# A change to a kernel

A Trainium2 kernel in raw Bass. Each change is traced through the code before it is run; then its result is given, and at the end why.

## The inputs

From the reference program:

~~~python
kernel_name = 'mk_sandwich_d1_jaxref_r4_b998a3'
~~~

The reference program's inputs, by name, type and shape:

~~~text
L0_attn_x: float32 [2, 2048, 256]
L0_attn_in_proj_W: float32 [2048, 256]
L0_attn_in_proj_b: float32 [2048]
L0_attn_conv_w: float32 [512, 4]
L0_attn_conv_b: float32 [512]
L0_attn_dyn_W: float32 [96, 512]
L0_attn_dyn_b: float32 [96]
L0_attn_dt_c: float32 [32]
L0_attn_selB_W: float32 [64, 512]
L0_attn_selC_W: float32 [64, 512]
L0_attn_seldt_W: float32 [32, 512]
L0_attn_beta_W: float32 [32, 512]
L0_attn_beta_b: float32 [32]
L0_attn_rg_W: float32 [32, 512]
L0_attn_rg_b: float32 [32]
L0_attn_ug_W: float32 [32, 512]
L0_attn_ug_b: float32 [32]
L0_attn_Q_W: float32 [1024, 512]
L0_attn_out_W: float32 [256, 512]
L0_attn_D: float32 [512]
L0_attn_rms_w: float32 [256]
L0_attn_gn_w: float32 [512]
L0_attn_gn_b: float32 [512]
L0_ffn_Wr: float32 [256, 8]
L0_ffn_W1: float32 [8, 256, 1024]
L0_ffn_b1: float32 [8, 1024]
L0_ffn_W2: float32 [8, 1024, 256]
L0_ffn_b2: float32 [8, 256]
~~~

## The kernel

This version passes the check below. Parts that the changes do not touch are left out, as marked.

~~~python
from contextlib import ExitStack
import concourse.bass as bass
from concourse import mybir
F32 = mybir.dt.float32
U32 = mybir.dt.uint32
ALU = mybir.AluOpType
ACT = mybir.ActivationFunctionType
AX = mybir.AxisListType
P = 128
B, S, DM, DI, H, HD = 2, 2048, 256, 512, 32, 16
L = S // P
KM, KI = DM // P, DI // P
NCH = S // 512
NSM = 11
E, FF = 8, 1024
FT = FF // P
NV = KI * NCH
NF = NCH * 2 * FT
C_CW, C_CB, C_BV, C_BZ, C_D, C_GW, C_GB, C_RMS = 0, 16, 20, 24, 28, 32, 36, 40
NCOL = 42
def build(nc, x, wv, wz, wk, wq, wsm, wo, cols, bk_row, bsm_row, dtc_row, rope, ident_d, group_d,
          wr, w1, b1, w2, b2, out):
    with ExitStack() as ctx:
        def sb(name, shape, dt=F32):
            return ctx.enter_context(nc.sbuf_tensor(name, shape, dt))
        def sem(name):
            return ctx.enter_context(nc.semaphore(name))
        kap = sb("kap", [P, L * 1024])
        uT = sb("uT", [P, KI * S])
        xnT = sb("xnT", [P, KM, S])
        wshare = sb("wshare", [P, 4096])
        wz_s = sb("wz_s", [P, KM, DI])
        wk_s = sb("wk_s", [P, KM, 2, DI])
        wo_s = sb("wo_s", [P, KI, DM])
        coef = sb("coef", [P, 11 * 512])
        work = sb("work", [P, 7680])
        col = sb("col", [P, NCOL])
        bk_s = sb("bk_s", [1, 2 * DI])
        bsm_s = sb("bsm_s", [P, NSM * H])
        dtc_s = sb("dtc_s", [P, H])
        ident = sb("ident", [P, P])
        group = sb("group", [P, P])
        onerow = sb("onerow", [1, P])
        endf = sb("endf", [P, 12 * H])
        small = sb("small", [P, 576])
        wr_s = sb("wr_s", [P, KM, E])
        idx = sb("idx", [1, 8], U32)
        ps = ctx.enter_context(nc.psum_tensor("ps", [P, 8, 512], F32))
        kap4 = kap[:].rearrange("p (j i n) -> p j i n", j=L, i=2)
        VB = 19 * P
        vbuf = [kap[:, i * VB:(i + 1) * VB].rearrange("p (j c) -> p j c", c=P) for i in range(2)]
        cacc = [work[:, i * S:(i + 1) * S] for i in range(2)]
        sall = kap[:, 2 * VB + 2 * S:2 * VB + 2 * S + L * NSM * H].rearrange(
            "p (j q h) -> p q j h", j=L, q=NSM)
        sall_j = kap[:, 2 * VB + 2 * S:2 * VB + 2 * S + L * NSM * H].rearrange("p (j n) -> p j n", j=L)
        uT3 = uT[:].rearrange("p (g t) -> p g t", g=KI)
        x_c = coef[:, 0:L * DM].rearrange("p (j d) -> p j d", j=L)
        wv_s = wshare[:, 0:KM * DI].rearrange("p (k n) -> p k n", k=KM)
        wsm_s = wshare[:, KM * DI:KM * DI + KI * NSM * H].rearrange("p (k n) -> p k n", k=KI)
        wq_s = wshare[:, :].rearrange("p (k i n) -> p k i n", k=KI, i=2)
        w1_s = uT[:, 0:4096].rearrange("p (e k n) -> p e k n", e=2, k=KM)
        w2_s = uT[:, 4096:8192].rearrange("p (e f n) -> p e f n", e=2, f=FT)
        cf = coef[:].rearrange("p (q j h) -> p q j h", q=11, j=L)
        G_, H_, RHO, CV, CVS = 0, 4, 8, 9, 10
        r_tok = kap4[:, :, 1, 0:DM]
        x1_tok = kap4[:, :, 0, 0:DM]
        PSt = work[:, 0:3072].rearrange("p (a c n) -> p a c n", a=2, c=3)
        tmp = work[:, 3072:7680]
        mt = work[:, 0:3072].rearrange("p (c o g i) -> p c o g i", o=2, g=KI, i=3)
        st6 = small[:, 0:96].rearrange("p (j s) -> p j s", s=6)
        mv = small[:, 96:128].rearrange("p (j s) -> p j s", s=2)
        mean1, rs1 = small[:, 128:144], small[:, 144:160]
        t0, t1, t2 = small[:, 160:176], small[:, 176:192], small[:, 192:208]
        gst6 = small[:, 208:304].rearrange("p (g n s) -> p g n s", g=KI, n=NCH)
        gmv = small[:, 304:312].rearrange("p (g s) -> p g s", s=2)
        gq = small[:, 312:320].rearrange("p (g s) -> p g s", s=2)
# ... lines 77 to 88 left out
        xr_loaded = sem("xr_loaded")
        wa_loaded = sem("wa_loaded")
        wq_loaded = sem("wq_loaded")
        ex_loaded = sem("ex_loaded")
        out_first = sem("out_first")
        out_last = sem("out_last")
        xc_ready = sem("xc_ready")
        xt_ready = sem("xt_ready")
        xt_done = sem("xt_done")
        v_ready = sem("v_ready")
        v_done = sem("v_done")
        conv_done = sem("conv_done")
        u_ready = sem("u_ready")
        sm_ready = sem("sm_ready")
        sm_done = sem("sm_done")
# ... lines 104 to 146 left out
        vec_chain = sem("vec_chain")
        act_chain = sem("act_chain")
        def ybuf(j):
            return tmp[:, 4096:4608] if j % 2 else work[:, 2560:3072]
        def szb(i):
            return work[:, (i % 2) * 512:(i % 2 + 1) * 512]
        def y2(n):
            return work[:, 2048 + (n % 2) * 2048:2048 + (n % 2 + 1) * 2048].rearrange("p (g t) -> p g t", g=KI)
        def hbuf(i):
            return work[:, (i % 4) * 512:(i % 4 + 1) * 512]
        def HS(n):
            return work[:, n * 512:(n + 1) * 512].rearrange("p (j h) -> p j h", j=L)
        block = ctx.enter_context(nc.Block())
        @block.sync
        def _(sp):
            def load(dst, src):
                sp.dma_start(dst, src).then_inc(consts_loaded, 16)
            def load_x(b):
                if b > 0:
                    sp.wait_ge(x2_ready, b * L)
                sp.dma_start(x_c, x[b].rearrange("(c j) d -> c j d", j=L)).then_inc(x_loaded, 16)
            def load_wa(b):
                if b > 0:
                    sp.wait_ge(kq_ready, b * 2 * L)
                sp.dma_start(wv_s, wv.rearrange("(k p) n -> p k n", p=P)).then_inc(wa_loaded, 16)
                sp.dma_start(wsm_s, wsm.rearrange("(k p) n -> p k n", p=P)).then_inc(wa_loaded, 16)
            load_x(0)
            load(ident[:], ident_d[:])
# ... lines 175 to 184 left out
            for b in range(B):
                if b > 0:
                    sp.wait_ge(f_ready, b * L)
                sp.dma_start(HS(14), rope[:]).then_inc(rope_loaded, 16)
                sp.wait_ge(sm_ready, b * L + L)
                sp.dma_start(wq_s, wq.rearrange("(k p) i n -> p k i n", p=P)).then_inc(wq_loaded, 16)
                sp.wait_ge(y_ready, b * L + L)
# ... lines 192 to 203 left out
                if b + 1 < B:
                    load_x(b + 1)
                    load_wa(b + 1)
                for n in range(NCH):
                    sp.wait_ge(out_ready, b * NCH + n + 1)
                    sp.dma_start(out[b].rearrange("(c j) d -> c j d", j=L)[:, 4 * n:4 * n + 4], x1_tok[:, 4 * n:4 * n + 4]
                                 ).then_inc(out_first if n < 2 else out_last, 16)
            sp.wait_ge(out_first, 32 * B)
            sp.wait_ge(out_last, 32 * B)
        @block.tensor
        def _(pe):
            mm, tr = nc.tensor.matmul, nc.tensor.transpose
            def normed_x(b):
                if b > 0:
                    pe.wait_ge(f_used, b * L)
                for j in range(L):
                    pe.wait_ge(xc_ready, b * L + j + 1)
                    if j >= 2:
                        pe.wait_ge(xt_done, b * L + j - 1)
                    for k in range(KM):
                        t = tr(ps[:, 4 + j % 2, k * P:(k + 1) * P], x_c[:, j, k * P:(k + 1) * P], ident[:])
                    t.then_inc(xt_ready, 1)
            def values(b):
                pe.wait_ge(wa_loaded, b * 32 + 32)
                pe.wait_ge(xt_done, b * L + L)
                for i in range(KI * NCH):
                    g, n = i // NCH, i % NCH
                    if i >= 4:
                        pe.wait_ge(v_done, b * NV + i - 3)
                    for k in range(KM):
                        t = mm(ps[:, i % 4, :], wv_s[:, k, g * P:(g + 1) * P], xnT[:, k, n * 512:(n + 1) * 512],
                               start=(k == 0), stop=(k == KM - 1))
                    t.then_inc(v_ready, 1)
            def head_projections(b):
                pe.wait_ge(u_ready, b * KI + KI)
                for j in range(L):
                    if j >= 2:
                        pe.wait_ge(sm_done, b * L + j - 1)
                    for k in range(KI):
                        t = mm(ps[:, 6 + j % 2, 0:NSM * H], uT3[:, k, j * P:(j + 1) * P], wsm_s[:, k, :],
                               start=(k == 0), stop=(k == KI - 1))
                    t.then_inc(sm_ready, 1)
            def token_u(b, i, j):
                if i >= 2:
                    pe.wait_ge(ut_used, 2 * L * b + i - 1)
                for g in range(KI):
                    t = tr(ps[:, 4 + i % 2, g * P:(g + 1) * P], uT3[:, g, j * P:(j + 1) * P], ident[:])
                t.then_inc(ut_ready, 1)
            def keys(b):
                pe.wait_ge(v_done, b * NV + KI * NCH)
                for i in range(L):
                    j = L - 1 - i
                    if i >= 2:
                        pe.wait_ge(kq_used, 2 * L * b + i - 1)
                    for c in range(2):
                        o = ps[:, 2 * (i % 2) + c, :]
                        for k in range(KM):
                            mm(o, xnT[:, k, j * P:(j + 1) * P], wk_s[:, k, c, :], start=(k == 0), stop=False)
                        t = mm(o, onerow[:], bk_s[:, c * DI:(c + 1) * DI], start=False, stop=True)
                    t.then_inc(kq_ready, 1)
                    token_u(b, i, j)
            def turn_ends(b):
                pe.wait_ge(kq_used, 2 * L * b + L)
                pe.wait_ge(ut_used, 2 * L * b + L)
                for o in range(2):
                    pe.wait_ge(end_ready, b * 2 + o + 1)
                    for c in range(3):
                        for g in range(KI):
                            t = tr(ps[:, 3 * o + c, g * P:(g + 1) * P],
                                   tmp[:, 3072 + c * 512 + g * P:3072 + c * 512 + (g + 1) * P], ident[:])
                    t.then_inc(end_turned, 1)
            def turn_starts(b):
                pe.wait_ge(scan_done, b + 1)
                hist = tmp[:, 0:129 * 12].rearrange("p (c g i) -> p i g c", g=KI, i=3)
                for o in range(2):
                    for g in range(KI):
                        t = tr(ps[:, 6 + o, g * P:(g + 1) * P], hist[:, o, g, 0:P], ident[:])
                t.then_inc(start_ready, 1)
            def turn_y(b, j):
                pe.wait_ge(y_ready, b * L + j + 1)
                if j >= 2:
                    pe.wait_ge(yt_done, b * L + j - 1)
                else:
                    pe.wait_ge(start_used, b + 1)
                for g in range(KI):
                    t = tr(ps[:, 6 + j % 2, g * P:(g + 1) * P], ybuf(j)[:, g * P:(g + 1) * P], ident[:])
                t.then_inc(yt_ready, 1)
            def queries(b):
                pe.wait_ge(wq_loaded, b * 16 + 16)
                pe.wait_ge(mt_ready, b * 2 + 2)
                for j in range(L):
                    token_u(b, L + j, j)
                    if j >= 2:
                        pe.wait_ge(kq_used, 2 * L * b + L + j - 1)
                    for c in range(2):
                        for k in range(KI):
                            t = mm(ps[:, 2 * (j % 2) + c, :], uT3[:, k, j * P:(j + 1) * P], wq_s[:, k, c, :],
                                   start=(k == 0), stop=(k == KI - 1))
                    t.then_inc(kq_ready, 1)
                    if j == 0:
                        turn_starts(b)
                    if j >= 2:
                        turn_y(b, j - 2)
                turn_y(b, L - 2)
                turn_y(b, L - 1)
            def group_sums(b):
                pe.wait_ge(yt_done, b * L + L)
                pe.wait_ge(gq_ready, b + 1)
                mm(ps[:, 6, 0:8], group[:], gq.rearrange("p g s -> p (g s)"),
                   start=True, stop=True).then_inc(gsum_ready, 1)
            def gates_and_output(b):
                pe.wait_ge(kq_used, 2 * L * b + 2 * L)
                pe.wait_ge(ut_used, 2 * L * b + 2 * L)
                def z(n):
                    for g in range(KI):
                        i = n * KI + g
                        if i >= 4:
                            pe.wait_ge(sz_ready, b * NV + i - 3)
                        for k in range(KM):
                            t = mm(ps[:, i % 4, :], wz_s[:, k, g * P:(g + 1) * P],
                                   xnT[:, k, n * 512:(n + 1) * 512], start=(k == 0), stop=(k == KM - 1))
                        t.then_inc(z_ready, 1)
                z(0)
                for n in range(NCH):
                    if n + 1 < NCH:
                        z(n + 1)
                    pe.wait_ge(y2_ready, b * NV + (n + 1) * KI)
                    for q in range(4):
                        j = 4 * n + q
# ... lines 333 to 338 left out
            def turn_x2(b):
                for j in range(L):
                    pe.wait_ge(x2_ready, b * L + j + 1)
                    if j >= 2:
                        pe.wait_ge(x2t_done, b * L + j - 1)
                    for k in range(KM):
                        t = tr(ps[:, 6 + j % 2, k * P:(k + 1) * P], r_tok[:, j, k * P:(k + 1) * P], ident[:])
                    t.then_inc(x2t_ready, 1)
            def router(b):
                pe.wait_ge(x2t_done, b * L + L)
                pe.wait_ge(pooled_ready, b + 1)
                for k in range(KM):
                    t = mm(ps[0:1, 6, 0:E], pooled[:, k:k + 1], wr_s[:, k, :], start=(k == 0), stop=(k == KM - 1))
                t.then_inc(logit_ready, 1)
                pe.wait_ge(wrow_ready, b + 1)
                mm(ps[:, 7, 0:2], onerow[:], wrow[:, 0:2], start=True, stop=True).then_inc(wb_ready, 1)
            def experts(b):
                pe.wait_ge(ex_loaded, b * 128 + 128)
                pe.wait_ge(w2s_ready, b + 1)
                def up(n, f):
                    i = n * 2 * FT + f
                    if i >= 4:
                        pe.wait_ge(h_done, b * NF + i - 3)
                    for k in range(KM):
                        t = mm(ps[:, i % 4, :], w1_s[:, f // FT, k, (f % FT) * P:(f % FT + 1) * P],
                               xnT[:, k, n * 512:(n + 1) * 512], start=(k == 0), stop=(k == KM - 1))
                    t.then_inc(h_ready, 1)
                def down(n, f):
                    i = n * 2 * FT + f
                    pe.wait_ge(h_done, b * NF + i + 1)
                    for q in range(4):
                        if f == 0 and n > 0:
                            pe.wait_ge(f_used, b * L + 4 * (n - 1) + q + 1)
                        t = mm(ps[:, 4 + q, 0:DM], hbuf(i)[:, q * P:(q + 1) * P], w2_s[:, f // FT, f % FT, :],
                               start=(f == 0), stop=(f == 2 * FT - 1))
                        if f == 2 * FT - 1:
                            t.then_inc(f_ready, 1)
                for i in range(NCH * 2 * FT + 2):
                    if i < NCH * 2 * FT:
                        up(i // (2 * FT), i % (2 * FT))
                    if i >= 2:
                        down((i - 2) // (2 * FT), (i - 2) % (2 * FT))
            pe.wait_ge(consts_loaded, 16 * 10)
            pe.wait_ge(const_ready, 1)
            for b in range(B):
                normed_x(b)
                values(b)
                head_projections(b)
                keys(b)
                turn_ends(b)
                queries(b)
                group_sums(b)
                gates_and_output(b)
                turn_x2(b)
                router(b)
                experts(b)
        @block.scalar
        def _(act):
            n_chain = [0]
            af = nc.scalar.activation
            def link(ins):
                n_chain[0] += 1
                ins.then_inc(act_chain, 1)
                act.wait_ge(act_chain, n_chain[0])
            def root(b, k, dst, src, eps):
                act.wait_ge(st_vec, b * 7 + k)
                af(dst, src, ACT.Sqrt, bias=eps).then_inc(st_act, 1)
            def x_roots(b):
                for k, (src, eps) in enumerate(((mv[:, :, 1], eps5), (t0, eps6))):
                    act.wait_ge(x_asked, b * 2 + k + 1)
                    af(t1, src, ACT.Sqrt, bias=eps).then_inc(x_rooted, 1)
            def normed_x(b):
                for j in range(L):
                    act.wait_ge(xt_ready, b * L + j + 1)
                    for k in range(KM):
                        t = af(xnT[:, k, j * P:(j + 1) * P], ps[:, 4 + j % 2, k * P:(k + 1) * P], ACT.Copy,
                               scale=col[:, C_RMS + k:C_RMS + k + 1])
                    t.then_inc(xt_done, 1)
            def values_and_u(b):
                if b > 0:
                    act.wait_ge(out_first, 32 * b)
                for g in range(KI + 1):
                    if g < KI:
                        if g >= 2:
                            act.wait_ge(conv_done, b * KI + g - 1)
                        for n in range(NCH):
                            i = g * NCH + n
                            act.wait_ge(v_ready, b * NV + i + 1)
                            af(vbuf[g % 2][:, 3 + 4 * n:7 + 4 * n, :],
                               ps[:, i % 4, :].rearrange("p (j c) -> p j c", c=P),
                               ACT.Identity, bias=col[:, C_BV + g:C_BV + g + 1]).then_inc(v_done, 1)
                    if g >= 1:
                        act.wait_ge(conv_done, b * KI + g)
                        af(uT3[:, g - 1, :], cacc[(g - 1) % 2], ACT.Silu).then_inc(u_ready, 1)
            def heads(b):
                act.wait_ge(hd_vec, b * 5 + 1)
                for t, src in ((HS(0), sall[:, 0]), (HS(1), sall[:, 3]), (sp_t, dtc_s[:])):
                    link(af(t, src, ACT.Abs))
                    link(af(t, t, ACT.Exp, scale=-1.0))
                    af(t, t, ACT.Ln, bias=one_c).then_inc(hd_act, 1)
                af(sall[:, 8:11], sall[:, 8:11], ACT.Sigmoid).then_inc(hd_act, 1)
                act.wait_ge(hd_vec, b * 5 + 2)
                af(HS(4), HS(3), ACT.Abs).then_inc(hd_act, 1)
                act.wait_ge(hd_vec, b * 5 + 3)
                af(HS(9), HS(9), ACT.Ln).then_inc(hd_act, 1)
                act.wait_ge(hd_vec, b * 5 + 4)
                af(HS(9), HS(9), ACT.Tanh, scale=0.5).then_inc(hd_act, 1)
                act.wait_ge(hd_vec, b * 5 + 5)
                af(work[:, 12 * 512:15 * 512], work[:, 9 * 512:12 * 512], ACT.Sqrt).then_inc(hd_act, 1)
            def passes(b):
                act.wait_ge(end_turned, b * 2 + 2)
                for o in range(2):
                    for i in range(3):
                        t = af(mt[:, :, o, :, i].rearrange("p c g -> p g c"),
                               ps[:, 3 * o + i, :].rearrange("p (g c) -> p g c", g=KI), ACT.Copy)
                    t.then_inc(mt_ready, 1)
                for j in range(L):
                    act.wait_ge(yt_ready, b * L + j + 1)
                    af(kap4[:, j, 0, :], ps[:, 6 + j % 2, :], ACT.Copy).then_inc(yt_done, 1)
            def gates_and_norms(b):
                root(b, 1, gt, gt, eps5)
                for i in range(KI * NCH):
                    g = i % KI
                    act.wait_ge(z_ready, b * NV + i + 1)
                    if i >= 2:
                        act.wait_ge(y2_ready, b * NV + i - 1)
                    af(szb(i), ps[:, i % 4, :], ACT.Silu, bias=col[:, C_BZ + g:C_BZ + g + 1]
                       ).then_inc(sz_ready, 1)
                root(b, 2, t1, mv[:, :, 1], eps5)
                root(b, 3, t1, mv[:, :, 1], eps5)
                for j in range(L):
                    act.wait_ge(x2t_ready, b * L + j + 1)
                    for k in range(KM):
                        t = af(xnT[:, k, j * P:(j + 1) * P], ps[:, 6 + j % 2, k * P:(k + 1) * P], ACT.Identity,
                               accum_out=pool_j[:, k, j:j + 1])
                    t.then_inc(x2t_done, 1)
            def chunk_root(b, n):
                root(b, 4 + n, t1[:, 4 * n:4 * n + 4], mv[:, 4 * n:4 * n + 4, 1], eps5)
            def experts(b):
                act.wait_ge(idx_cady, b + 1)
                af(wrow[:, 2:3], wrow[:, 3:4], ACT.Exp).then_inc(st_act, 1)
                if b + 1 < B:
                    x_roots(b + 1)
                act.wait_ge(ex_loaded, b * 128 + 128)
                for i in range(NCH * 2 * FT):
                    f = i % (2 * FT)
                    act.wait_ge(h_ready, b * NF + i + 1)
                    af(hbuf(i), ps[:, i % 4, :], ACT.Gelu, bias=b1_s[:, f // FT, f % FT:f % FT + 1]
                       ).then_inc(h_done, 1)
                    if i >= 2 * FT and f == 5:
                        chunk_root(b, i // (2 * FT) - 1)
                chunk_root(b, NCH - 1)
            act.wait_ge(consts_loaded, 16 * 10)
            act.wait_ge(const_ready, 1)
            x_roots(0)
            for b in range(B):
# ... lines 495 to 501 left out
        def _(dve):
            n_chain = [0]
            v = nc.vector
            def link(ins):
                n_chain[0] += 1
                ins.then_inc(vec_chain, 1)
                dve.wait_ge(vec_chain, n_chain[0])
            def step(ins):
                n_chain[0] += 1
                ins.then_inc(vec_chain, 1)
                dve.wait_ge(vec_chain, n_chain[0] - 1)
            tt, tsc = v.tensor_tensor, v.tensor_scalar
            def stt(o, a, s1, c, op0, op1):
                return v.scalar_tensor_tensor(out=o, in0=a, scalar=s1, in1=c, op0=op0, op1=op1)
            MUL, ADD, SUB, MAX = ALU.mult, ALU.add, ALU.subtract, ALU.max
            def stats(js, src):
                for j in js:
                    step(v.bn_stats(st6[:, j, :], src[:, j, :]))
                dve.wait_ge(vec_chain, n_chain[0])
                for j in js:
                    step(v.bn_aggr(mv[:, j, :], st6[:, j, :]))
                dve.wait_ge(vec_chain, n_chain[0])
            def inverse_std(b, k):
                v.tensor_copy(m2, mv[:, :, 0]).then_inc(st_vec, 1)
                dve.wait_ge(st_vec, b * 7 + k)
                dve.wait_ge(st_act, b * 8 + k)
                link(v.reciprocal(rs2, t1))
            def normed_x(b):
                dve.wait_ge(x_loaded, b * 16 + 16)
                stats(range(L), x_c)
                v.tensor_copy(mean1, mv[:, :, 0]).then_inc(x_asked, 1)
                dve.wait_ge(x_asked, b * 2 + 1)
                dve.wait_ge(x_rooted, b * 2 + 1)
                link(v.reciprocal(rs1, t1))
                link(tt(t0, rs1, rs1, MUL))
                tt(t0, t0, mv[:, :, 1], MUL).then_inc(x_asked, 1)
                dve.wait_ge(x_asked, b * 2 + 2)
                dve.wait_ge(x_rooted, b * 2 + 2)
                link(v.reciprocal(t2, t1))
                link(tt(t2, t2, rs1, MUL))
                for j in range(L):
                    tsc(x_c[:, j, :], x_c[:, j, :], mean1[:, j:j + 1], t2[:, j:j + 1], SUB, MUL).then_inc(xc_ready, 1)
                dve.wait_ge(xc_ready, b * L + L)
            def convolution(b):
                for g in range(KI):
                    dve.wait_ge(v_done, b * NV + (g + 1) * NCH)
                    V, acc = vbuf[g % 2], cacc[g % 2].rearrange("p (j c) -> p j c", c=P)
                    if g >= 2:
                        dve.wait_ge(u_ready, b * KI + g - 1)
                    link(v.memset(V[:, 0:3, 0:1], 0.0))
                    link(v.tensor_copy(V[:, 0:3, 1:P], V[:, L:L + 3, 0:P - 1]))
                    w = lambda k: col[:, C_CW + 4 * g + k:C_CW + 4 * g + k + 1]
                    link(tsc(acc, V[:, 3:19, :], w(3), col[:, C_CB + g:C_CB + g + 1], MUL, ADD))
                    for k in (2, 1):
                        link(stt(acc, V[:, k:k + L, :], w(k), acc, MUL, ADD))
                    stt(acc, V[:, 0:L, :], w(0), acc, MUL, ADD).then_inc(conv_done, 1)
                    dve.wait_ge(conv_done, b * KI + g + 1)
            def heads(b):
                if b > 0:
                    dve.wait_ge(out_last, 32 * b)
                for j in range(L):
                    dve.wait_ge(sm_ready, b * L + j + 1)
                    tt(sall_j[:, j, :], ps[:, 6 + j % 2, 0:NSM * H], bsm_s[:], ADD).then_inc(sm_done, 1)
                    dve.wait_ge(sm_done, b * L + j + 1)
                tt(HS(2), sall[:, 1], sall[:, 2], ADD).then_inc(hd_vec, 1)
                dve.wait_ge(hd_vec, b * 5 + 1)
                dve.wait_ge(rope_loaded, b * 16 + 16)
                tt(HS(3), HS(2), HS(14), ADD).then_inc(hd_vec, 1)
                dve.wait_ge(hd_vec, b * 5 + 2)
                dve.wait_ge(hd_act, b * 8 + 3)
                link(stt(HS(0), sall[:, 0], 0.0, HS(0), MAX, ADD))
                link(stt(HS(1), sall[:, 3], 0.0, HS(1), MAX, ADD))
                link(stt(spc, dtc_s[:], 0.0, sp_t, MAX, ADD))
                dve.wait_ge(hd_act, b * 8 + 4)
                dve.wait_ge(hd_act, b * 8 + 5)
                link(stt(HS(5), HS(4), 1e-4, HS(0), ADD, ADD))
                link(v.reciprocal(HS(5), HS(5)))
                link(tt(HS(5), HS(5), spc.unsqueeze(1).to_broadcast([P, L, H]), MUL))
                link(tt(HS(5), HS(5), HS(1), ADD))
                link(stt(HS(6), HS(5), 0.5, HS(0), MUL, MUL))
                link(stt(HS(7), HS(5), 0.5, HS(3), MUL, MUL))
                link(tt(HS(8), HS(6), HS(6), MUL))
                link(tt(HS(2), HS(7), HS(7), MUL))
                link(tsc(HS(4), HS(6), 1.0, None, ADD))
                link(tt(HS(4), HS(4), HS(4), MUL))
                link(tt(HS(4), HS(4), HS(2), ADD))
                link(v.reciprocal(HS(4), HS(4)))
                link(tsc(HS(5), HS(6), -1.0, None, ADD))
                link(tt(HS(5), HS(5), HS(5), MUL))
                link(tt(HS(5), HS(5), HS(2), ADD))
                link(tt(HS(9), HS(5), HS(4), MUL))
                tsc(HS(9), HS(9), 1e-19, None, MAX).then_inc(hd_vec, 1)
                dve.wait_ge(hd_vec, b * 5 + 3)
                link(tt(HS(8), HS(8), HS(2), ADD))
                link(tsc(HS(8), HS(8), -1.0, 1.0, MUL, ADD))
                link(tt(HS(0), HS(8), HS(4), MUL))
                link(tsc(HS(0), HS(0), 1e-16, None, ADD))
                link(stt(HS(1), HS(7), 2.0, HS(4), MUL, MUL))
                link(tt(HS(10), HS(0), HS(0), MUL))
                link(tt(HS(3), HS(1), HS(1), MUL))
                link(tt(HS(10), HS(10), HS(3), ADD))
                link(v.tensor_copy(HS(11), sall[:, 8]))
                dve.wait_ge(hd_act, b * 8 + 6)
                tt(HS(9), HS(9), sall[:, 9], MUL).then_inc(hd_vec, 1)
                dve.wait_ge(hd_vec, b * 5 + 4)
                dve.wait_ge(hd_act, b * 8 + 7)
                link(tsc(HS(4), HS(9), -1.0, 1.0, MUL, ADD))
                link(v.reciprocal(HS(4), HS(4)))
                link(stt(HS(9), HS(9), -2.0, HS(4), MUL, MUL))
                tsc(HS(9), HS(9), 1e-6, None, MAX).then_inc(hd_vec, 1)
                dve.wait_ge(hd_vec, b * 5 + 5)
                dve.wait_ge(hd_act, b * 8 + 8)
# ... lines 614 to 630 left out
                for j in range(1, L):
# ... lines 632 to 636 left out
                    step(tt(HS(8)[:, L - 1 - j], HS(8)[:, L - j], rho[:, L - j], MUL))
                dve.wait_ge(vec_chain, n_chain[0])
                C, Sn = HS(6), HS(7)
                link(tt(cf[:, CVS], cf[:, CV], HS(8), MUL))
# ... lines 641 to 650 left out
                step(tt(cf[:, H_ + 3], C, sall[:, 7], MUL))
                dve.wait_ge(vec_chain, n_chain[0])
                ef = endf[:].rearrange("p (q c h) -> p q c h", q=4, c=3)
                link(v.tensor_copy(ef[:, 0, 2], C[:, L - 1]))
# ... lines 655 to 659 left out
            def by_head(ap, n):
                return ap.rearrange("p i (h d) -> p i h d", h=H) if n else ap.rearrange("p (h d) -> p h d", h=H)
            def wide(ap):
                return ap.unsqueeze(len(ap.shape)).to_broadcast([*ap.shape, HD])
            def pass_1(b):
                link(v.memset(work[:, 0:3072], 0.0))
                link(v.memset(PSt[:, 0, 0], 1.0))
                link(v.memset(PSt[:, 1, 1], 1.0))
                X = tmp[:, 0:2048].rearrange("p (a i n) -> p a i n", a=2, i=2)
                g = tmp[:, 2048:3072].rearrange("p (a n) -> p a n", a=2)
                vs = tmp[:, 3072:3584]
                T = tmp[:, 3584:4608].rearrange("p (a n) -> p a n", a=2)
                def key_product(i, c):
                    K = by_head(ps[:, 2 * (i % 2) + c, :], 0).unsqueeze(1).to_broadcast([P, 2, H, HD])
                    dst = T if c else kap4[:, L - 1 - i]
                    return tt(by_head(dst, 1), K, wide(cf[:, G_ + c:G_ + c + 3:2, L - 1 - i]), MUL)
                def P_times_k(i):
                    return tt(X, PSt[:, :, 0:2], kap4[:, L - 1 - i].unsqueeze(1).to_broadcast([P, 2, 2, DI]), MUL)
                dve.wait_ge(kq_ready, 2 * L * b + 1)
                link(key_product(0, 0))
                key_product(0, 1).then_inc(kq_used, 1)
                dve.wait_ge(kq_used, 2 * L * b + 1)
                link(tt(kap4[:, L - 1], kap4[:, L - 1], T, ADD))
                dve.wait_ge(kq_ready, 2 * L * b + 2)
                link(key_product(1, 0))
                link(P_times_k(0))
                for i in range(L):
                    j = L - 1 - i
                    if i >= 1:
                        step(tt(PSt[:, :, 2], PSt[:, :, 2], T, ADD))
                    step(tt(g, X[:, :, 0], X[:, :, 1], ADD))
                    dve.wait_ge(ut_ready, 2 * L * b + i + 1)
                    tt(by_head(vs, 0), by_head(ps[:, 4 + i % 2, :], 0), wide(cf[:, CVS, j]), MUL).then_inc(ut_used, 1)
                    dve.wait_ge(vec_chain, n_chain[0])
                    step(tt(X, g.unsqueeze(2).to_broadcast([P, 2, 2, DI]),
                            kap4[:, j].unsqueeze(1).to_broadcast([P, 2, 2, DI]), MUL))
                    dve.wait_ge(ut_used, 2 * L * b + i + 1)
                    if i + 1 < L:
                        key_product(i + 1, 1).then_inc(kq_used, 1)
                    dve.wait_ge(vec_chain, n_chain[0])
                    step(tt(PSt[:, :, 0:2], PSt[:, :, 0:2], X, SUB))
                    if i + 1 < L:
                        dve.wait_ge(kq_used, 2 * L * b + i + 2)
                        step(tt(kap4[:, j - 1], kap4[:, j - 1], T, ADD))
                    if i + 2 < L:
                        dve.wait_ge(kq_ready, 2 * L * b + i + 3)
                        step(key_product(i + 2, 0))
                    else:
                        dve.wait_ge(vec_chain, n_chain[0])
                    step(tt(T, g, vs.unsqueeze(1).to_broadcast([P, 2, DI]), MUL))
                    if i + 1 < L:
                        step(P_times_k(i + 1))
                dve.wait_ge(vec_chain, n_chain[0])
                link(tt(PSt[:, :, 2], PSt[:, :, 2], T, ADD))
            def chunk_scan(b):
                ef = endf[:].rearrange("p (o a c h) -> p o a c h", o=2, a=2, c=3)
                X = tmp[:, 0:3072].rearrange("p (a c n) -> p a c n", a=2, c=3)
                M = tmp[:, 3072:4608].rearrange("p (c n) -> p c n", c=3)
                for o in range(2):
                    for a in range(2):
                        link(tt(by_head(X[:, a], 1), by_head(PSt[:, a], 1), wide(ef[:, o, a]), MUL))
                    if o:
                        dve.wait_ge(end_turned, b * 2 + 1)
                    tt(M, X[:, 0], X[:, 1], ADD).then_inc(end_ready, 1)
                    dve.wait_ge(end_ready, b * 2 + o + 1)
                hist = tmp[:, 0:129 * 12].rearrange("p (c g i) -> p c g i", g=KI, i=3)
                flat = tmp[:, 0:129 * 12].rearrange("p (c n) -> p c n", n=12)
                prod = tmp[:, 1600:1624].rearrange("p (q o g i) -> p q o g i", q=2, o=2, g=2)
                maps2 = tmp[:, 1664:3200].rearrange("p (c o g i) -> p c o g i", o=2, g=KI, i=3)
                maps4 = tmp[:, 3200:3968].rearrange("p (c o g i) -> p c o g i", o=2, g=KI, i=3)
                link(v.memset(hist, 1.0))
                link(v.memset(hist[:, 0, :, 0:2], 0.0))
                dve.wait_ge(mt_ready, b * 2 + 2)
                for src, dst, n in ((mt, maps2, P // 2), (maps2, maps4, P // 4)):
                    X = [coef[:, a * 1024:a * 1024 + n * 12].rearrange("p (c g i) -> p c g i", g=KI, i=3)
                         for a in range(2)]
                    for o in range(2):
                        for a in range(2):
                            step(tt(X[a], src[:, 1::2, o, :, a:a + 1].to_broadcast([P, n, KI, 3]), src[:, 0::2, a], MUL))
                        dve.wait_ge(vec_chain, n_chain[0])
                        link(tt(dst[:, :, o], X[0], X[1], ADD))
                        link(tt(dst[:, :, o, :, 2], dst[:, :, o, :, 2], src[:, 1::2, o, :, 2], ADD))
                for c in range(P // 4 - 1):
                    for q in range(2):
                        step(tt(prod[:, q], maps4[:, c, :, 2 * q:2 * q + 2],
                                hist[:, 4 * c, 2 * q:2 * q + 2].unsqueeze(1).to_broadcast([P, 2, 2, 3]), MUL))
                    for q in range(2):
                        step(v.tensor_reduce(hist[:, 4 * c + 4, 2 * q:2 * q + 2, 0:2].rearrange("p g o -> p o g"),
                                             prod[:, q], AX.X, ADD))
                dve.wait_ge(vec_chain, n_chain[0])
                for src, d, n in ((maps2, 2, P // 4), (mt, 1, P // 2)):
                    X = coef[:, 0:n * 24].rearrange("p (c o n) -> p c o n", c=n, o=2)
                    for o in range(2):
                        step(tt(X[:, :, o], src[:, 0::2, o].rearrange("p c g i -> p c (g i)"),
                                flat[:, 0:P:2 * d], MUL))
                    dve.wait_ge(vec_chain, n_chain[0])
                    for o in range(2):
                        step(v.tensor_reduce(hist[:, d:P:2 * d, :, o], X[:, :, o].rearrange("p c (g i) -> p c g i", i=3),
                                             AX.X, ADD))
                    dve.wait_ge(vec_chain, n_chain[0])
                v.tensor_copy(hist[:, P, :, 2], hist[:, 0, :, 2]).then_inc(scan_done, 1)
                dve.wait_ge(scan_done, b + 1)
            def pass_2(b):
                st = work[:, 0:1024].rearrange("p (i n) -> p i n", i=2)
                sr = work[:, 1024:2048].rearrange("p (i n) -> p i n", i=2)
                Y = tmp[:, 0:1024].rearrange("p (i n) -> p i n", i=2)
# ... lines 766 to 768 left out
                def value(j):
                    dve.wait_ge(ut_ready, 2 * L * b + L + j + 1)
                    tt(by_head(vh, 0), by_head(ps[:, 4 + j % 2, :], 0), wide(cf[:, CV, j]), MUL).then_inc(ut_used, 1)
                def turned(j, c):
                    return tt(by_head(T1 if c else T0, 1), by_head(st[:, c], 0).unsqueeze(1).to_broadcast([P, 2, H, HD]),
                              wide(cf[:, H_ + c:H_ + c + 3:2, j]), MUL)
# ... lines 775 to 778 left out
                for j in range(L + 1):
# ... lines 780 to 785 left out
                    else:
                        dve.wait_ge(vec_chain, n_chain[0])
                    if outp:
                        step(turned(j - 1, 0))
                    else:
                        dve.wait_ge(vec_chain, n_chain[0])
                    if rec:
                        step(tt(Y, k, sr, MUL))
                    if outp:
                        step(turned(j - 1, 1))
                    if not (rec and outp):
                        dve.wait_ge(vec_chain, n_chain[0])
                    if rec:
                        step(tt(e, Y[:, 0], Y[:, 1], ADD))
                    if outp:
                        step(tt(T0, T0, T1, ADD))
                    if not (rec and outp):
                        dve.wait_ge(vec_chain, n_chain[0])
                    if rec:
                        step(tt(e, vh, e, SUB))
                    if outp:
                        dve.wait_ge(kq_ready, 2 * L * b + L + j)
                        tt(T0, T0, ps[:, 2 * ((j - 1) % 2):2 * ((j - 1) % 2) + 2, :], MUL).then_inc(kq_used, 1)
                    dve.wait_ge(vec_chain, n_chain[0])
                    if rec:
                        step(tt(Y, k, e.unsqueeze(1).to_broadcast([P, 2, DI]), MUL))
                    if outp:
# ... lines 813 to 815 left out
                        tt(ybuf(j - 1), T0[:, 0], T0[:, 1], ADD).then_inc(y_ready, 1)
                    dve.wait_ge(vec_chain, n_chain[0])
                    if rec:
                        step(tt(st, sr, Y, ADD))
                    if outp:
                        dve.wait_ge(y_ready, b * L + j)
                    if j + 1 < L:
                        value(j + 1)
                    dve.wait_ge(vec_chain, n_chain[0])
                    if j % 4 == 2 and j > 4:
                        group_stats(b, j // 4 - 1)
                dve.wait_ge(y_ready, b * L + L)
                group_stats(b, NCH - 1)
            def group_stats(b, n):
                dve.wait_ge(yt_done, b * L + 4 * n + 4)
                for g in range(KI):
                    step(v.bn_stats(gst6[:, g, n, :], kap4[:, 4 * n:4 * n + 4, 0, g * P:(g + 1) * P]))
            def group_norm(b):
                dve.wait_ge(vec_chain, n_chain[0])
                for g in range(KI):
                    link(v.bn_aggr(gmv[:, g, :], gst6[:, g].rearrange("p n s -> p (n s)")))
# ... lines 837 to 850 left out
            def residual(b, n):
                js = range(4 * n, 4 * n + 4)
                for j in js:
                    step(tsc(r_tok[:, j], x_c[:, j], mean1[:, j:j + 1], rs1[:, j:j + 1], SUB, MUL))
                dve.wait_ge(vec_chain, n_chain[0])
                for j in js:
                    dve.wait_ge(o_ready, b * L + j + 1)
                    tt(r_tok[:, j], r_tok[:, j], ps[:, 4 + j % 2, 0:DM], ADD).then_inc(o_used, 1)
                dve.wait_ge(o_used, b * L + 4 * n + 4)
                stats(js, r_tok)
            def gates_and_norms(b):
                dve.wait_ge(xr_loaded, b * 16 + 16)
                for n in range(NCH):
                    for g in range(KI):
                        i = n * KI + g
                        ty = work[:, 1024 + (i % 2) * 512:1536 + (i % 2) * 512]
                        link(tsc(ty.rearrange("p (j c) -> p j c", c=P), kap4[:, 4 * n:4 * n + 4, 0, g * P:(g + 1) * P], gA[:, g:g + 1], gB[:, g:g + 1], MUL, ADD))
                        dve.wait_ge(sz_ready, b * NV + i + 1)
                        link(tt(ty, ty, szb(i), MUL))
                        if n >= 2:
                            dve.wait_ge(o_ready, b * L + 4 * (n - 1))
                        stt(y2(n)[:, g, :], uT3[:, g, n * 512:(n + 1) * 512], col[:, C_D + g:C_D + g + 1], ty, MUL, ADD).then_inc(y2_ready, 1)
                        dve.wait_ge(y2_ready, b * NV + i + 1)
                    if n >= 1:
                        residual(b, n - 1)
                residual(b, NCH - 1)
                inverse_std(b, 2)
                for j in range(L):
                    step(tsc(r_tok[:, j], r_tok[:, j], m2[:, j:j + 1], rs2[:, j:j + 1], SUB, MUL))
                dve.wait_ge(vec_chain, n_chain[0])
                link(tt(x1_tok, r_tok, x_c, ADD))
                stats(range(L), x1_tok)
                inverse_std(b, 3)
                for j in range(L):
                    tsc(r_tok[:, j], x1_tok[:, j], m2[:, j:j + 1], rs2[:, j:j + 1], SUB, MUL).then_inc(x2_ready, 1)
                dve.wait_ge(x2_ready, b * L + L)
            def router(b):
                dve.wait_ge(x2t_done, b * L + L)
                link(v.tensor_reduce(pooled, pool_j, AX.X, ADD))
                tsc(pooled, pooled, 1.0 / S, None, MUL).then_inc(pooled_ready, 1)
                dve.wait_ge(pooled_ready, b + 1)
                dve.wait_ge(logit_ready, b + 1)
# ... lines 893 to 905 left out
                b2c = coef[:, 4096:4096 + DM]
                link(tsc(b2c, b2c, wbc[:, 0:1], None, MUL))
                link(stt(b2c, coef[:, 4096 + DM:4096 + 2 * DM], wbc[:, 1:2], b2c, MUL, ADD))
                link(tsc(w2_s[:, 0], w2_s[:, 0], wbc[:, 0:1], None, MUL))
                tsc(w2_s[:, 1], w2_s[:, 1], wbc[:, 1:2], None, MUL).then_inc(w2s_ready, 1)
                dve.wait_ge(w2s_ready, b + 1)
            def experts(b):
                b2c = coef[:, 4096:4096 + DM]
                for n in range(NCH):
                    js = range(4 * n, 4 * n + 4)
                    for j in js:
                        dve.wait_ge(f_ready, b * L + j + 1)
                        tt(r_tok[:, j], ps[:, 4 + j % 4, 0:DM], b2c, ADD).then_inc(f_used, 1)
                    dve.wait_ge(f_used, b * L + 4 * n + 4)
                    stats(js, r_tok)
                    cs = slice(4 * n, 4 * n + 4)
                    v.tensor_copy(m2[:, cs], mv[:, cs, 0]).then_inc(st_vec, 1)
                    dve.wait_ge(st_vec, b * 7 + 4 + n)
                    dve.wait_ge(st_act, b * 8 + 5 + n)
                    link(v.reciprocal(rs2[:, cs], t1[:, cs]))
                    for j in js:
                        step(tsc(r_tok[:, j], r_tok[:, j], m2[:, j:j + 1], rs2[:, j:j + 1], SUB, MUL))
                    dve.wait_ge(vec_chain, n_chain[0])
                    tt(x1_tok[:, cs], r_tok[:, cs], x1_tok[:, cs], ADD).then_inc(out_ready, 1)
                dve.wait_ge(out_ready, b * NCH + NCH)
            link(v.memset(eps5, 1e-5))
            link(v.memset(eps6, 1e-6))
            link(v.memset(one_c, 1.0))
            v.memset(onerow[:], 1.0).then_inc(const_ready, 1)
            dve.wait_ge(const_ready, 1)
            dve.wait_ge(consts_loaded, 16 * 10)
            normed_x(0)
            for b in range(B):
                convolution(b)
                heads(b)
                pass_1(b)
                chunk_scan(b)
                pass_2(b)
                group_norm(b)
                gates_and_norms(b)
                router(b)
                if b + 1 < B:
                    normed_x(b + 1)
                experts(b)
def program(nc, arrays):
    def dram(name, a):
        return nc.dram_tensor(f"in_{name}", a.shape, F32, kind="ExternalInput").ap()
    args = {name: dram(name, a) for name, a in arrays.items()}
    out = nc.dram_tensor("out", (B, S, DM), F32, kind="ExternalOutput").ap()
    build(nc, **args, out=out)
def kernel(**inputs):
    import numpy as np
    import concourse.bacc as bacc
    from concourse.bass_utils import run_bass_kernel_spmd
    t = {k.replace("L0_attn_", "a_").replace("L0_ffn_", "f_"): np.asarray(v) for k, v in inputs.items()}
    W, bias = t["a_in_proj_W"], t["a_in_proj_b"]
    def by_component(w):
        return np.moveaxis(w.reshape(-1, 2, w.shape[-1]), 1, 0)
    def tiles(v):
        return v.reshape(-1, P).T
# ... lines 966 to 991 left out
~~~

## The check

Each version is built for the chip and then run in the instruction-level simulator with its race detector on. The run must end, and the outputs must be finite and agree with the reference within bounds. A version can fail by a data race, a semaphore race, a deadlock, NaN or inf, wrong values, a read of memory that it has not written, or a refusal by the build. The simulator fills memory that was never written with NaN and refuses most reads of bytes that still belong to an earlier tile.

## Change 1, to the kernel above

~~~diff
--- before.py
+++ after.py
@@ -15,6 +15,7 @@
 E, FF = 8, 1024
 FT = FF // P
 NV = KI * NCH
+ORDER = (3, 0, 1, 2)
 NF = NCH * 2 * FT
 C_CW, C_CB, C_BV, C_BZ, C_D, C_GW, C_GB, C_RMS = 0, 16, 20, 24, 28, 32, 36, 40
 NCOL = 42
@@ -48,11 +49,11 @@
         ps = ctx.enter_context(nc.psum_tensor("ps", [P, 8, 512], F32))
         kap4 = kap[:].rearrange("p (j i n) -> p j i n", j=L, i=2)
         VB = 19 * P
-        vbuf = [kap[:, i * VB:(i + 1) * VB].rearrange("p (j c) -> p j c", c=P) for i in range(2)]
-        cacc = [work[:, i * S:(i + 1) * S] for i in range(2)]
-        sall = kap[:, 2 * VB + 2 * S:2 * VB + 2 * S + L * NSM * H].rearrange(
+        vbuf = kap[:, 0:KI * VB].rearrange("p (g j c) -> p g j c", g=KI, c=P)
+        cacc = [work[:, i * 2048:(i + 1) * 2048].rearrange("p (g t) -> p g t", g=KI) for i in range(2)]
+        sall = kap[:, KI * VB:KI * VB + L * NSM * H].rearrange(
             "p (j q h) -> p q j h", j=L, q=NSM)
-        sall_j = kap[:, 2 * VB + 2 * S:2 * VB + 2 * S + L * NSM * H].rearrange("p (j n) -> p j n", j=L)
+        sall_j = kap[:, KI * VB:KI * VB + L * NSM * H].rearrange("p (j n) -> p j n", j=L)
         uT3 = uT[:].rearrange("p (g t) -> p g t", g=KI)
         x_c = coef[:, 0:L * DM].rearrange("p (j d) -> p j d", j=L)
         wv_s = wshare[:, 0:KM * DI].rearrange("p (k n) -> p k n", k=KM)
@@ -223,24 +224,24 @@
                     for k in range(KM):
                         t = tr(ps[:, 4 + j % 2, k * P:(k + 1) * P], x_c[:, j, k * P:(k + 1) * P], ident[:])
                     t.then_inc(xt_ready, 1)
-            def values(b):
-                pe.wait_ge(wa_loaded, b * 32 + 32)
-                pe.wait_ge(xt_done, b * L + L)
-                for i in range(KI * NCH):
-                    g, n = i // NCH, i % NCH
+            def values(b, m):
+                n = ORDER[m]
+                for g in range(KI):
+                    i = m * KI + g
                     if i >= 4:
                         pe.wait_ge(v_done, b * NV + i - 3)
                     for k in range(KM):
                         t = mm(ps[:, i % 4, :], wv_s[:, k, g * P:(g + 1) * P], xnT[:, k, n * 512:(n + 1) * 512],
                                start=(k == 0), stop=(k == KM - 1))
                     t.then_inc(v_ready, 1)
-            def head_projections(b):
-                pe.wait_ge(u_ready, b * KI + KI)
-                for j in range(L):
-                    if j >= 2:
-                        pe.wait_ge(sm_done, b * L + j - 1)
+            def head_projections(b, m):
+                pe.wait_ge(u_ready, b * NCH + m + 1)
+                for i in range(4 * m, 4 * m + 4):
+                    j = i
+                    if i >= 2:
+                        pe.wait_ge(sm_done, b * L + i - 1)
                     for k in range(KI):
-                        t = mm(ps[:, 6 + j % 2, 0:NSM * H], uT3[:, k, j * P:(j + 1) * P], wsm_s[:, k, :],
+                        t = mm(ps[:, 6 + i % 2, 0:NSM * H], uT3[:, k, j * P:(j + 1) * P], wsm_s[:, k, :],
                                start=(k == 0), stop=(k == KI - 1))
                     t.then_inc(sm_ready, 1)
             def token_u(b, i, j):
@@ -382,8 +383,14 @@
             pe.wait_ge(const_ready, 1)
             for b in range(B):
                 normed_x(b)
-                values(b)
-                head_projections(b)
+                pe.wait_ge(wa_loaded, b * 32 + 32)
+                pe.wait_ge(xt_done, b * L + L)
+                for m in range(NCH):
+                    values(b, m)
+                    if m >= 2:
+                        head_projections(b, m - 2)
+                head_projections(b, NCH - 2)
+                head_projections(b, NCH - 1)
                 keys(b)
                 turn_ends(b)
                 queries(b)
@@ -417,19 +424,20 @@
             def values_and_u(b):
                 if b > 0:
                     act.wait_ge(out_first, 32 * b)
-                for g in range(KI + 1):
-                    if g < KI:
-                        if g >= 2:
-                            act.wait_ge(conv_done, b * KI + g - 1)
-                        for n in range(NCH):
-                            i = g * NCH + n
+                    act.wait_ge(out_last, 32 * b)
+                for m in range(NCH + 2):
+                    if m < NCH:
+                        n = ORDER[m]
+                        for g in range(KI):
+                            i = m * KI + g
                             act.wait_ge(v_ready, b * NV + i + 1)
-                            af(vbuf[g % 2][:, 3 + 4 * n:7 + 4 * n, :],
+                            af(vbuf[:, g, 3 + 4 * n:7 + 4 * n, :],
                                ps[:, i % 4, :].rearrange("p (j c) -> p j c", c=P),
                                ACT.Identity, bias=col[:, C_BV + g:C_BV + g + 1]).then_inc(v_done, 1)
-                    if g >= 1:
-                        act.wait_ge(conv_done, b * KI + g)
-                        af(uT3[:, g - 1, :], cacc[(g - 1) % 2], ACT.Silu).then_inc(u_ready, 1)
+                    if m >= 2:
+                        n = m - 2
+                        act.wait_ge(conv_done, b * NV + (n + 1) * KI)
+                        af(uT3[:, :, n * 512:(n + 1) * 512], cacc[n % 2], ACT.Silu).then_inc(u_ready, 1)
             def heads(b):
                 act.wait_ge(hd_vec, b * 5 + 1)
                 for t, src in ((HS(0), sall[:, 0]), (HS(1), sall[:, 3]), (sp_t, dtc_s[:])):
@@ -542,27 +550,33 @@
                 for j in range(L):
                     tsc(x_c[:, j, :], x_c[:, j, :], mean1[:, j:j + 1], t2[:, j:j + 1], SUB, MUL).then_inc(xc_ready, 1)
                 dve.wait_ge(xc_ready, b * L + L)
-            def convolution(b):
+            def convolution(b, m):
+                n = m
+                dve.wait_ge(v_done, b * NV + min(m + 2, NCH) * KI)
+                if m == 0:
+                    link(v.memset(vbuf[:, :, 0:3, 0:1], 0.0))
+                    link(v.tensor_copy(vbuf[:, :, 0:3, 1:P], vbuf[:, :, L:L + 3, 0:P - 1]))
+                if m >= 2:
+                    dve.wait_ge(u_ready, b * NCH + m - 1)
+                w = lambda g, k: col[:, C_CW + 4 * g + k:C_CW + 4 * g + k + 1]
+                acc = [cacc[m % 2][:, g].rearrange("p (j c) -> p j c", c=P) for g in range(KI)]
                 for g in range(KI):
-                    dve.wait_ge(v_done, b * NV + (g + 1) * NCH)
-                    V, acc = vbuf[g % 2], cacc[g % 2].rearrange("p (j c) -> p j c", c=P)
-                    if g >= 2:
-                        dve.wait_ge(u_ready, b * KI + g - 1)
-                    link(v.memset(V[:, 0:3, 0:1], 0.0))
-                    link(v.tensor_copy(V[:, 0:3, 1:P], V[:, L:L + 3, 0:P - 1]))
-                    w = lambda k: col[:, C_CW + 4 * g + k:C_CW + 4 * g + k + 1]
-                    link(tsc(acc, V[:, 3:19, :], w(3), col[:, C_CB + g:C_CB + g + 1], MUL, ADD))
-                    for k in (2, 1):
-                        link(stt(acc, V[:, k:k + L, :], w(k), acc, MUL, ADD))
-                    stt(acc, V[:, 0:L, :], w(0), acc, MUL, ADD).then_inc(conv_done, 1)
-                    dve.wait_ge(conv_done, b * KI + g + 1)
+                    step(tsc(acc[g], vbuf[:, g, 3 + 4 * n:7 + 4 * n, :], w(g, 3), col[:, C_CB + g:C_CB + g + 1], MUL, ADD))
+                for k in (2, 1):
+                    for g in range(KI):
+                        step(stt(acc[g], vbuf[:, g, k + 4 * n:k + 4 * n + 4, :], w(g, k), acc[g], MUL, ADD))
+                dve.wait_ge(vec_chain, n_chain[0])
+                for g in range(KI):
+                    stt(acc[g], vbuf[:, g, 4 * n:4 * n + 4, :], w(g, 0), acc[g], MUL, ADD).then_inc(conv_done, 1)
+                dve.wait_ge(conv_done, b * NV + (m + 1) * KI)
+            def collect(b, m):
+                if b > 0 and m == 0:
+                    dve.wait_ge(out_last, 32 * b)
+                for i in range(4 * m, 4 * m + 4):
+                    dve.wait_ge(sm_ready, b * L + i + 1)
+                    tt(sall_j[:, i, :], ps[:, 6 + i % 2, 0:NSM * H], bsm_s[:], ADD).then_inc(sm_done, 1)
+                dve.wait_ge(sm_done, b * L + 4 * m + 4)
             def heads(b):
-                if b > 0:
-                    dve.wait_ge(out_last, 32 * b)
-                for j in range(L):
-                    dve.wait_ge(sm_ready, b * L + j + 1)
-                    tt(sall_j[:, j, :], ps[:, 6 + j % 2, 0:NSM * H], bsm_s[:], ADD).then_inc(sm_done, 1)
-                    dve.wait_ge(sm_done, b * L + j + 1)
                 tt(HS(2), sall[:, 1], sall[:, 2], ADD).then_inc(hd_vec, 1)
                 dve.wait_ge(hd_vec, b * 5 + 1)
                 dve.wait_ge(rope_loaded, b * 16 + 16)
@@ -936,7 +950,11 @@
             dve.wait_ge(consts_loaded, 16 * 10)
             normed_x(0)
             for b in range(B):
-                convolution(b)
+                for m in range(NCH):
+                    convolution(b, m)
+                    if m >= 1:
+                        collect(b, m - 1)
+                collect(b, NCH - 1)
                 heads(b)
                 pass_1(b)
                 chunk_scan(b)
~~~

### Trace

1. Hunks in order.
   - `ORDER = (3, 0, 1, 2)` is new.
   - `vbuf` becomes one [P, 4, 19, 128] view of `kap`. `cacc` becomes two [P, 4, 512] views of `work`. `sall` and `sall_j` start at `KI * VB`.
   - PE: `values(b, m)` and `head_projections(b, m)` work per chunk (banks 0-3 and 6-7; `v_done`, `v_ready`, `u_ready`, `sm_done`, `sm_ready`). The driver interleaves them and takes over the `wa_loaded` and `xt_done` waits.
   - ACT: `values_and_u` works per chunk and gains an `out_last` wait.
   - DVE: `convolution(b, m)` and `collect(b, m)` work per chunk. `conv_done` counts 16 per batch. `heads` loses its collecting loop. The driver interleaves.

2. Space and views. VB = 2432, so `vbuf` covers `kap` 0..9728. `sall` has 16·11·32 = 5632 elements, 9728..15360, inside the 16384 of `kap`. The two meet at 9728 without overlap, so `collect` may write `sall` while `vbuf` is still read. `cacc` is `work` 0..2048 and 2048..4096, the bytes used before. No allocation grows.

3. Does each chunk find its inputs? Chunk n fills slots 3+4n..6+4n. The fill order is chunk 3 (slots 15-18), 0 (3-6), 1 (7-10), 2 (11-14). DVE waits on `min(m + 2, NCH) * KI`, which is 8, 12, 16, 16.
   - m=0: `v_done` ≥ 8 means chunks 3 and 0 are in. The halo copy reads slots 16-18 from chunk 3 and writes slots 0-2, columns 1..127; the memset writes column 0. The taps read slots 0-6, all written.
   - m=1: at 12, chunk 1 is in, and slots 4-10 are read. m=2: at 16, slots 8-14. m=3: slots 12-18.
   - No tap reads an unwritten slot.

4. Can ACT overwrite slots being read? During conv 0 (slots 0-6, 16-18), ACT may write 7-10 and 11-14; during conv 1 (4-10), it may write 11-14. These are disjoint. Halo slots 0-2 are written by DVE only.

5. The `step` chain. `step` waits for count n-1, so two neighbouring instructions may overlap, and the skill page on VectorE warns that the DRAIN does not make a same-engine read-after-write safe. The order is four `tsc` on acc[0..3], then four `stt` for k=2, then four for k=1. Each `stt` on acc[g] comes four instructions after that accumulator's previous writer, and the wait before it covers everything but the immediate predecessor. `dve.wait_ge(vec_chain, n_chain[0])` precedes the k=0 round. Its four operations touch separate accumulators, and `conv_done` is then awaited. The halo memset and copy are `link`ed. The chain holds.

6. `cacc` reuse. conv 2 rewrites `cacc[0]` after `u_ready` ≥ 1, the Silu of chunk 0. conv 3 waits for 2, the Silu of chunk 1. ACT reads chunk n after `conv_done` ≥ 4(n+1): 4, 8, 12, 16 for b=0, and 20 first for b=1. Could `heads` write HS(2), `work` 1024..1536, while ACT still reads `cacc`? The last `sm_ready` follows `u_ready` = 4 on PE, and `collect(b, 3)` waits for it, so all Silus are finished.

7. Deadlock run, b=0.
   - PE issues values 0, 1, 2; ACT drains i=0..11. DVE passes 8 and finishes conv 0 (`conv_done` 4), then passes 12 and does conv 1 (8).
   - ACT at m=2 needs `conv_done` 4 and sets `u_ready` 1. PE `head_projections(0)` starts: i=0,1 are free, i=2 needs `sm_done` 1, i=3 needs 2. DVE is then in `collect(0)`, which supplies them.
   - PE values 3 needs `v_done` up to 12, already there. ACT drains 12..15, sees `conv_done` 8 and sets `u_ready` 2. DVE conv 2 needs `v_done` 16 and `u_ready` 1. PE heads 1 needs `u_ready` 2 and, at i=4, `sm_done` 3; `collect(1)` drains it.
   - conv 3 needs `u_ready` 2, met. ACT m=4 needs 12 and m=5 needs 16, from conv 2 and conv 3. heads 2 and 3 wait for `u_ready` 3 and 4, and `collect(2)`, `collect(3)` follow. No cycle appears.
   - For b=1, ACT's added `out_last` ≥ 32 depends on the SP output DMAs of b=0, which depend on DVE `experts(0)`. ACT's own `chunk_root` calls come earlier in its queue. Again no cycle.

8. PSUM. `values` with i ≥ 4 waits `v_done` i-3, which is the ACT read of bank i%4. Head i waits `sm_done` i-1, the DVE read of i-2 in the same bank; i=4 needs 3, also across chunk borders. The new concurrency puts DVE on banks 6-7 beside ACT on 0-3, which are separate banks. For b=1, banks 6-7 last held expert sums, and `pe.wait_ge(f_used, b * L)` in `normed_x` covers them. `keys` reuses banks 0-3 after `v_done` 16.

9. Batch 1 and `kap`. `x1_tok` rows j lie at 1024j. Rows 8 and 9 start at 8192 and 9216, so the wider `vbuf` reaches rows stored by the n=2 DMA. Is that read ordered? `act.wait_ge(out_last, 32 * b)` requires both DMAs of 16, and the skill page on DMA says the full increment means all data landed. `out_first` covers rows 0-7. DVE's halo writes follow `v_done`, hence the same waits. `collect` keeps its own `out_last` wait before `sall`. DVE's last use of `r_tok` there precedes the `out_ready` that released the DMAs.

10. Other overwrites. `uT` holds expert weights of b=0 until the first Silu of b=1. That Silu follows `v_ready` of b=1, and the TensorE page says MATMULs complete in program order, so the expert matmuls are done. The wq load over `wshare` waits for all `sm_ready`, which follows all `values` in PE order. Both moved PE waits, `wa_loaded` and `xt_done`, stand before the first `values`. `sall` is read in `heads` after `sm_done` reaches its final count. The later `pass_1` writes to `kap` follow `heads` on DVE; lines 614-659 of `heads` are partly left out and are not judged.

11. Operands. The halo copy is [P, 4, 3, 127], three free dims, and Silu is [P, 4, 512] on both sides. Partitions remain dim 0. Token order matches: chunk n is j = 4n..4n+3, each 128 columns, stored at `n * 512` of `uT3`.

12. Weighing. No fault was found. The riskiest new access is ACT's write of `vbuf` groups 2 and 3 over rows still being stored from the previous batch, closed by `act.wait_ge(out_last, 32 * b)`. Next is the halo copy at m=0, closed by `v_done` ≥ 8 with chunk 3 first in `ORDER`. The version is expected to pass, with a small reserve for left-out lines.

Verdict before the run: it passes the check (chance of passing: 92 in 100).

### Result

The version passed the check.

## Why change 1 passed

A near version read memory that it had not written, or went out of bounds:

~~~text
RuntimeError: Attempt to read data for sbuf tensor kap (id: 6) accessed memory that's partially uninitialized
~~~

From that version to this one (the hunks that bear on the fault; 5 others are left out):

~~~diff
--- before.py
+++ after.py
@@ -551,11 +552,9 @@
                 dve.wait_ge(xc_ready, b * L + L)
             def convolution(b, m):
-                n = ORDER[m]
-                dve.wait_ge(v_done, b * NV + (m + 1) * KI)
+                n = m
+                dve.wait_ge(v_done, b * NV + min(m + 2, NCH) * KI)
                 if m == 0:
                     link(v.memset(vbuf[:, :, 0:3, 0:1], 0.0))
                     link(v.tensor_copy(vbuf[:, :, 0:3, 1:P], vbuf[:, :, L:L + 3, 0:P - 1]))
-                if m == 1:
-                    pass
                 if m >= 2:
                     dve.wait_ge(u_ready, b * NCH + m - 1)
~~~

The easiest place to break is the three-slot overlap between chunks. Tap k of chunk n reads slots k+4n to k+4n+3, so each convolution also needs the last three slots of the chunk before it. Chunk 0 needs halo slots 0-2, which `tensor_copy` takes from slots 16-18 of chunk 3.

This version fills in `ORDER`, 3, 0, 1, 2, but convolves with `n = m`. The wait `min(m + 2, NCH) * KI` asks for 8, 12, 16 and 16. At 8, chunks 3 and 0 are in. Each later step has the chunk it convolves and the one before, so slots 0-6, 4-10, 8-14 and 12-18 are all written when read.

The near version had `n = ORDER[m]` and waited for `(m + 1) * KI`. At m=0 it convolved chunk 3 with `v_done` at 4, when only slots 15-18 were sure to be written and the copy had added only the halo, slots 0-2. Tap 3 reads 15-18 and is fine. Tap 2 reads 14-17, and slot 14 belongs to chunk 2, not yet produced.

The message names `kap` and "partially uninitialized"; the tap-2 read is the likely instruction. The deciding rule comes from the message and the code: the simulator refuses most reads of unwritten SBUF, and here it refused one of `kap`.

On a chip. No chip run of this version is shown, and a pass in the simulator leaves that open.

The trace in hindsight. The forecast was right. Step 3 decided it: the waits 8, 12, 16, 16 were set against slots 0-6, 4-10, 8-14 and 12-18, and they recount correctly. Its line "No tap reads an unwritten slot" is the point the near version's message tests. Two details are off, and neither changes the verdict. Step 4 lets ACT write slots 11-14 during conv 0, but ACT waits for `conv_done` 4 at m=2 before it fills chunk 2. Step 12 names `vbuf` groups 2 and 3 for the `out_last` wait, but group 2 ends at 7296, within rows 0-7 that `out_first` covers; only group 3 reaches rows 8 and 9.

The result settles the simulator's side of the doubts on `cacc` reuse, the deadlock run and the batch-1 overwrite of `kap`. Step 12 ranked the `out_last` overwrite above the chunk order; no near run without that wait is shown, so its need is not run. Step 10 left lines 614-659 of `heads` unjudged.

To carry over. When a convolution is split into chunks filled out of order, list for each chunk the slots its taps read, including the overlap with the chunk before, and check that the producer count waited for covers both in fill order.
